# A change to a kernel

A Trainium2 kernel in raw Bass. Each change is traced through the code before it is run; then its result is given, and at the end why.

## The inputs

The reference program's inputs, by name, type and shape:

~~~text
x: float32 [6250, 512]
src: int32 [100000]
dst: int32 [100000]
node_vec1: float32 [6250, 1]
L0_gnn_W1: float32 [512, 8]
L0_gnn_b1: float32 [8]
L0_gnn_gamma: float32 [8]
L0_gnn_beta: float32 [8]
L0_gnn_W2: float32 [8, 512]
L0_gnn_b2: float32 [512]
L0_ffn_w_gate: float32 [1408, 512]
L0_ffn_w_up: float32 [1408, 512]
L0_ffn_w_down: float32 [512, 1408]
L1_gnn_alpha: float32 []
L1_gnn_W: float32 [512, 512]
L1_gnn_b: float32 [512]
L1_ffn_switch_w: float32 [16, 512]
L1_ffn_switch_b: float32 [16]
L1_ffn_expert_w: float32 [16, 512, 512]
L1_ffn_expert_b: float32 [16, 512]
~~~

## The kernel

This version passes the check below. Parts that the changes do not touch are left out, as marked.

~~~python
import concourse.bass as bass
from concourse import mybir
from contextlib import ExitStack
F32 = mybir.dt.float32
F32R = mybir.dt.float32r
BF16 = mybir.dt.bfloat16
F16 = mybir.dt.float16
I32 = mybir.dt.int32
I16 = mybir.dt.int16
U32 = mybir.dt.uint32
ALU = mybir.AluOpType
ACT = mybir.ActivationFunctionType
AX = mybir.AxisListType.X
ds = bass.ds
P = 128
N = 6250
D = 512
DK = D // P
NT = -(-N // P)
LAST = N - (NT - 1) * P
G = 7
E = 100000
EB = 7
EP = 112
C = EB * EP
U = 20
# ... lines 27 to 31 left out
CX = C + U - 1
BY_U = -(-(1 << 16) // U)
assert all(n * BY_U >> 16 == n // U for n in range(C + 2 * U))
Q = 7
# ... lines 36 to 56 left out
RING = 4
# ... lines 58 to 62 left out
H = 8
H3 = 3 * H
HX = 32
F = 1408
FB = F // P
NX = 16
CAP = int(1.2 * N / NX)
ET = -(-CAP // P)
XW = D + 4
FIRST = 64
EPS = 1e-5
# ... lines 74 to 76 left out
class Steps:
    def __init__(self, eng, sem):
        self.eng, self.sem, self.n, self.i, self.per = eng, sem, 0, None, 0
    def body(self, i, per, first=0):
# ... lines 81 to 84 left out
    def step(self, ins):
        ins.then_inc(self.sem, 1)
        if self.i is None:
            self.n += 1
            self.eng.wait_ge(self.sem, self.n)
        else:
            self.k += 1
            self.eng.wait_ge(self.sem, self.i * self.per + (self.start + self.k))
def bc(ap, shape):
    return ap.to_broadcast(list(shape))
def wait_alone(eng, sem, value, fence):
    eng.wait_ge(sem, value)
    eng.sem_inc(fence, 1)
def gather_units(nc, pool, table, srcT, msg, landed, msg_ready, first=0):
    def arrived(u):
        pool.wait_ge(landed[u % 2], ((u - first) // 2 + 1) * V * 16)
# ... lines 101 to 118 left out
def chunk_at(nc, first, b, k, size):
    at = nc.s_assert_within(first + b * U + k, 0, CX - size, skip_runtime_bounds_check_because=
                            "first + units * U <= CX, as block A computes the ranges")
    return ds(at, size)
def build_unit(nc, dve, c0, units, units_done, dstT, first, numbers, rel, onehot, msg, rest, mstage, split, related, ready, used, msg_ready):
    with dve.Fori(0, units) as b:
# ... lines 125 to 127 left out
        at = chunk_at(nc, c0, b, 0, U)
        hi, mid, lo = (mstage[:, :, j * H:(j + 1) * H] for j in range(3))
        nc.vector.tensor_copy(hi, msg[:, at, :]).then_inc(split, 1)
        dve.wait_ge(split, n * 3 + 1)
        nc.vector.tensor_tensor(rest[:], msg[:, at, :], hi, ALU.subtract).then_inc(split, 1)
# ... lines 133 to 136 left out
        nc.vector.tensor_scalar(rel, dstT[:, at], first, None, ALU.subtract).then_inc(related, 1)
        dve.wait_ge(related, n + 1)
        full = (P, U // 2, P, 2)
# ... lines 140 to 150 left out
def build_units_beside(nc, dve, t, ahead, units_done, room, ranges, firsts, dstT, numbers, rel, pairs, related, ready, used):
    c0, units = range_loaded(nc, dve, ahead)
    dve.reg_mov(room, 1)
    with dve.Fori(0, units) as b:
        n = built(nc, dve, units_done)
        dve.wait_ge(used, room_for(nc, dve, room))
        at = chunk_at(nc, c0, b, 0, U)
        nc.vector.tensor_scalar(rel, dstT[:, at], firsts[:, t:t + 1], None, ALU.subtract).then_inc(related, 1)
        dve.wait_ge(related, n + 1)
        full = (P, U // 2, P, 2)
# ... lines 161 to 165 left out
def stage_units_beside(nc, act, t, ahead, units_done, room, ranges, msg, mstage, staged, used, msg_ready):
    c0, units = range_loaded(nc, act, ahead)
    act.reg_mov(room, 1)
    with act.Fori(0, units) as b:
# ... lines 170 to 172 left out
        nc.scalar.copy(mstage[:], msg[:, chunk_at(nc, c0, b, 0, U), :]).then_inc(staged, 1)
# ... lines 174 to 176 left out
def sum_rows(nc, pe, t, ahead, units_done, ranges, mstage, identb, zerob, acc, pairs, ready, staged, used):
    _, units = range_loaded(nc, pe, ahead)
# ... lines 179 to 189 left out
def sum_columns(nc, pe, t, units_done, ranges, own, mstage, identb, zerob, acc, onehot, ready, used):
    _, units = tile_range(pe, ranges, t)
# ... lines 192 to 202 left out
        last = nc.tensor.matmul(acc[j * HX:(j + 1) * HX, :], zerob[:], identb[:], start=False, stop=True)
    return last
GROUPS = ((0, 1, 2, 3), (4, 5, 6))
def groups(loop, part):
    def run(steps, body, g):
        ks = GROUPS[g]
        for step, j in steps:
# ... lines 210 to 213 left out
    first = {(FB - 1, 0.5): [(part.prepare, 0)], (FB - 1, 2): [(part.build, 0)]}
# ... lines 215 to 271 left out
class Part:
    def __init__(self, gate=nothing, up=nothing, low=nothing, down=nothing, prepare=nothing, build=nothing, sums=nothing, layer1=nothing,
                 stats=nothing, scale=nothing, norm=nothing, turn=nothing, residual=nothing, stats_rows=nothing, scale_rows=nothing,
                 rows=nothing,
# ... lines 276 to 278 left out
        self.build, self.sums, self.layer1 = build, sums, layer1
        self.stats, self.scale, self.norm, self.turn = stats, scale, norm, turn
        self.residual, self.stats_rows, self.scale_rows, self.rows = residual, stats_rows, scale_rows, rows
        self.enter, self.leave = enter, leave
def program(nc, x, src, dst, node_vec, W1, b1, gamma, beta, W2, b2, w_gate, w_up, w_down,
            alpha, Wg, bg, switch_w, switch_b, expert_w, expert_b, out):
    with ExitStack() as whole:
        def sb(ctx, name, shape, dt):
            return ctx.enter_context(nc.sbuf_tensor(name, shape, dt))
        def pb(ctx, name, shape, dt):
            return ctx.enter_context(nc.psum_tensor(name, shape, dt))
        stage_sems = []
        def sem(name):
            stage_sems.append(nc.alloc_semaphore(name=name))
            return stage_sems[-1]
# ... lines 294 to 300 left out
        extremes = dram("extremes", (2, C), F32)
        lo_rows = dram("lo_rows", (C, P), BF16)
        hi_rows = dram("hi_rows", (C, P), BF16)
# ... lines 304 to 310 left out
        ident = sb(whole, "ident", [P, P], F32)
        identb = sb(whole, "identb", [P, P], BF16)
        iota = sb(whole, "iota", [P, P], F32)
        srcT = sb(whole, "srcT", [P, C], I32)
        dstT = sb(whole, "dstT", [P, DX], I16)
        ranges = sb(whole, "ranges", [1, NT + 1], I32)
        dinv = sb(whole, "dinv", [P, NT], F32)
# ... lines 318 to 322 left out
        convs = whole.enter_context(ExitStack())
        hid = sb(convs, "hid", [P, NT, H], F32)
        own3 = sb(convs, "own3", [P, 2 * HT, HX], BF16)
# ... lines 326 to 335 stand in the diff
            src_f = sb(ctx, "src_f", [EP, EB * P], F32)
            dst_f = sb(ctx, "dst_f", [EP, EB * P], F32)
            hi_i = sb(ctx, "hi_i", [EP, EB * P], I32)
            row_i = sb(ctx, "row_i", [EP, EB * P], I32)
# ... lines 340 to 342 left out
            lohi_i = sb(ctx, "lohi_i", [P, 3, C], I32)
            lo_b = sb(ctx, "lo_b", [P, C], BF16)
            hi_b = sb(ctx, "hi_b", [P, C], BF16)
            mm = sb(ctx, "mm", [EP, 2, EB], F32)
            pres = sb(ctx, "pres", [EP, 3, EB, NT], F32)
            cid = sb(ctx, "cid", [EP, 2, EB], F32)
            span = sb(ctx, "span", [EP, 2, NT], F32)
# ... lines 350 to 372 stand in the diff
            oh = sb(ctx, "oh", [P, HB, HP, NT, 2], BF16)
            number = sb(ctx, "number_a", [P, P, 2], BF16)
            pT = [pb(ctx, f"pT{i}", [P, D], F32) for i in range(2)]
# ... lines 376 to 385 stand in the diff
                EA = 96
                lists = ((dst, dst_em, "dst_in"), (src, src_em, "src_in"))
                for lst, em, done in lists:
                    sp.dma_start(em[0:EA, :], lst[0:EA * EB * P].rearrange("(p c) -> p c", p=EA)).then_inc(s[done], 16)
                sp.wait_ge(s["cleared"], 2)
                for lst, em, done in lists:
# ... lines 392 to 404 stand in the diff
                sp.wait_ge(s["span"], 1)
                sp.dma_start(extremes.rearrange("m (p b) -> p m b", p=EP), mm[:]).then_inc(s["ext_out"], 16)
                sp.wait_ge(s["ranges"], 1)
                sp.dma_start(lasts, row[0:1, 0, :]).then_inc(s["ext_out"], 16)
                sp.wait_ge(s["lows"], 1)
                sp.dma_start(lo_rows.rearrange("(p c) q -> p (c q)", p=EP), low_b[:]).then_inc(s["ext_out"], 16)
                sp.wait_ge(s["highs"], 1)
                sp.dma_start(hi_rows.rearrange("(p c) q -> p (c q)", p=EP), high_b[:]).then_inc(s["ext_out"], 16)
                sp.wait_ge(s["ext_out"], 64)
# ... lines 414 to 417 left out
            def _(pool):
                own = Steps(pool, s["pool"])
                own.step(nc.gpsimd.memset(ident[:], 0.0))
                own.step(nc.gpsimd.affine_select(out=ident[:], in_=ident[:], compare_op=ALU.not_equal, fill=1.0,
                                                 base=0, pattern=[[-1, P]], channel_multiplier=1))
# ... lines 423 to 428 stand in the diff
                               allow_small_or_imprecise_dtypes=True)
                nc.gpsimd.iota(cid[:, 1, :], [[-1, EB]], base=1000, channel_multiplier=-EB,
# ... lines 431 to 433 left out
                nc.gpsimd.memset(dstT[:, C:DX], FAR).then_inc(s["const"], 1)
                nc.gpsimd.iota(number[:], [[1, P], [0, 2]], base=0, channel_multiplier=0,
                               allow_small_or_imprecise_dtypes=True).then_inc(s["numbers"], 1)
# ... lines 437 to 468 stand in the diff
                    nc.vector.tensor_tensor(ol[:, n % HB], bc(number[:].unsqueeze(1), (P, HP, P, 2)), bc(lo_pairs, (P, HP, P, 2)),
                                            ALU.is_equal).then_inc(s["ol"], 1)
                    nc.vector.tensor_tensor(oh[:, n % HB], bc(number[:, 0:NT].unsqueeze(1), (P, HP, NT, 2)), bc(hi_pairs, (P, HP, NT, 2)),
                                            ALU.is_equal).then_inc(s["oh"], 1)
                def extreme_tiles():
                    own.step(nc.vector.tensor_single_scalar(hi_i[:], dst_em[:], 7, ALU.arith_shift_right))
                    own.step(nc.vector.tensor_copy(hi_f[:].rearrange("p a b -> p (a b)"), hi_i[:]))
                    own.step(nc.vector.tensor_reduce(mm[:, 0, :], hi_f[:], AX, ALU.min))
                    own.step(nc.vector.tensor_reduce(mm[:, 1, :], hi_f[:], AX, ALU.max))
                def spans():
                    full = (EP, EB, NT)
                    tiles = bc(iota[0:EP, 0:NT].unsqueeze(1), full)
                    own.step(nc.vector.tensor_tensor(pres[:, 0], bc(mm[:, 0, :].unsqueeze(2), full), tiles, ALU.is_le))
                    own.step(nc.vector.tensor_tensor(pres[:, 1], bc(mm[:, 1, :].unsqueeze(2), full), tiles, ALU.is_ge))
                    own.step(nc.vector.tensor_tensor(pres[:, 2], pres[:, 0], pres[:, 1], ALU.mult))
                    for j in range(2):
                        own.step(nc.vector.tensor_tensor(pres[:, 0], pres[:, 2], bc(cid[:, j, :].unsqueeze(2), full), ALU.mult))
                        own.step(nc.vector.tensor_reduce(span[:, j, :], pres[:, 0].rearrange("p e t -> p t e"), AX, ALU.max))
                    dve.sem_inc(s["span"], 1)
                def span_rows():
                    dve.wait_ge(s["span_ps"], 1)
                    nc.vector.tensor_reduce(spanr[:], pL[0][0:2 * NT, 0:EP], AX, ALU.max).then_inc(s["spanr"], 1)
                def tile_ranges():
# ... lines 492 to 494 left out
                    own.step(nc.vector.tensor_scalar(r[2], r[1], -1.0, 1000.0, ALU.mult, ALU.add))
                    own.step(nc.vector.tensor_scalar_min(r[2], r[2], float(C - 1)))
                    own.step(nc.vector.tensor_sub(r[3], r[0], r[2]))
                    own.step(nc.vector.tensor_scalar(r[3], r[3], 1.0, float(U - 1), ALU.max, ALU.add))
                    own.step(nc.vector.tensor_scalar_mul(r[3], r[3], float(BY_U)))
# ... lines 500 to 502 left out
                    own.step(nc.vector.scalar_tensor_tensor(r[4], r[5], float(UNITS), r[2], ALU.mult, ALU.add))
                    own.step(nc.vector.memset(ranges[0:1, NT:NT + 1], UNITS))
                    own.step(nc.vector.tensor_copy(ranges[0:1, 0:NT], r[4]))
                    dve.sem_inc(s["ranges"], 1)
                def source_rows():
                    dve.wait_ge(s["src_in"], 48)
                    own.step(nc.vector.tensor_single_scalar(hi_i[:], src_em[:], 7, ALU.arith_shift_right))
                    own.step(nc.vector.tensor_single_scalar(row_i[:], src_em[:], P - 1, ALU.bitwise_and))
                    nc.vector.scalar_tensor_tensor(src_f[:], row_i[:], float(NT), hi_i[:], ALU.mult, ALU.add).then_inc(s["lists_f"], 1)
                def low_ids():
                    own.step(nc.vector.tensor_single_scalar(hi_i[:], src_em[:], 2 * P - 1, ALU.bitwise_and))
                    own.step(nc.vector.tensor_copy(low_b[:], hi_i[:]))
                    dve.sem_inc(s["lows"], 1)
# ... lines 516 to 522 stand in the diff
                dve.wait_ge(s["cleared"], 2)
                dve.wait_ge(s["dst_in"], 48)
                nc.vector.tensor_copy(dst_f[:], dst_em[:]).then_inc(s["lists_f"], 1)
                turned_list(0)
                turned_list(1)
                dve.wait_ge(s["lists_used"], 2)
                own.step(nc.vector.tensor_copy(lohi_i[:, 0, :], dstT[:, 0:C]))
                own.step(nc.vector.tensor_single_scalar(lohi_i[:, 1, :], lohi_i[:, 0, :], P - 1, ALU.bitwise_and))
                own.step(nc.vector.tensor_single_scalar(lohi_i[:, 2, :], lohi_i[:, 0, :], 7, ALU.arith_shift_right))
                own.step(nc.vector.tensor_copy(lo_b[:], lohi_i[:, 1, :]))
# ... lines 533 to 564 stand in the diff
                own.step(nc.vector.tensor_scalar_max(invdeg[:], pD[:, 0:NT], 1.0))
                own.step(nc.vector.reciprocal(invdeg[:], invdeg[:]))
# ... lines 567 to 598 stand in the diff
            def _(pe):
                pe.wait_ge(s["const"], 1)
                def turn_list(j):
                    lst, b0, b1 = LISTS[j]
                    pe.wait_ge(s["lists_f"], lst + 1)
                    if j >= 2:
                        pe.wait_ge(s["lists_used"], j - 1)
                    for b in range(b0, b1):
                        last = nc.tensor.transpose(pL[j % 2][:, (b - b0) * EP:(b - b0 + 1) * EP],
                                                   (dst_f, src_f)[lst][:, b * P:(b + 1) * P], ident[0:EP, 0:EP])
# ... lines 609 to 612 left out
                def spans():
                    pe.wait_ge(s["span"], 1)
                    pe.wait_ge(s["lists_used"], 4)
                    nc.tensor.transpose(pL[0][0:2 * NT, 0:EP], span[:].rearrange("p a b -> p (a b)"),
                                        ident[0:EP, 0:EP]).then_inc(s["span_ps"], 1)
                def span_row():
# ... lines 619 to 659 stand in the diff
        wgu_lo = sb(ffn, "wgu_lo", [P, 2 * FB, DK // 2, P], F32R)
        wscale = sb(ffn, "wscale", [P, 2 * FB, DK // 2], F32)
        onehot = sb(ffn, "onehot", [P, U, P], BF16)
        mstage = sb(ffn, "mstage", [P, U, H3], BF16)
        next_stage()
        s = {n: sem("b_" + n) for n in (
            "numbered lanes ext_in fence small_in wq ps hi lo_done dve msg onehot used agg agg_used var std hid2 stored "
            "tail picked d_wq d_ps d_hi d_lo d_out evens odds blanked besides prod reduced parts far numbers related staged fetched".split())}
        w_in = [sem(f"b_w_in{j}") for j in range(2)]
        wd_in = sem("b_wd_in")
        lo_in = [sem(f"b_lo_in{j}") for j in range(LB)]
        hi_in = [sem(f"b_hi_in{j}") for j in range(LB)]
        landed = [sem(f"b_landed{h}") for h in range(2)]
        with ExitStack() as ctx:
# ... lines 674 to 678 left out
            var = sb(ctx, "bvar", [P, NT], F32)
            rstd = sb(ctx, "rstd", [P, NT], F32)
            nw = sb(ctx, "bnw", [P, NT], F32)
# ... lines 682 to 697 left out
            ext = sb(ctx, "ext", [1, 2, C], F32)
# ... lines 699 to 725 left out
            def _(sp):
# ... lines 727 to 770 left out
                sp.dma_start(hid2_rows.rearrange("(p t) f -> p t f", t=NT), hid[:]).then_inc(s["stored"], 16)
                sp.wait_ge(s["stored"], 16)
            @block.gpsimd
            def _(pool):
# ... lines 775 to 784 left out
                nc.gpsimd.memset(msg[:, C:CX, :], 0.0).then_inc(s["tail"], 1)
# ... lines 786 to 789 left out
            def _(dve):
                own = Steps(dve, s["dve"])
                def quantize(w, q, n):
                    full = (P, n, P)
                    scale = sc[:, 0, 0:n]
# ... lines 795 to 799 left out
                def wide(q):
                    j, at = q % 2, q // 2 + q % 2 * FB
# ... lines 802 to 811 left out
                def wide_rest(q):
                    j, at = q % 2, q // 2 + q % 2 * FB
# ... lines 814 to 817 left out
                def down(i):
                    dve.wait_ge(wd_in, (i + 1) * 16)
                    quantize(wdraw[:], [wdq[:], under_q[:]], FB)
                    nc.vector.tensor_tensor(wdq[:], wdq[:], bc(sc[:, 0, 0:FB].unsqueeze(2), (P, FB, P)), ALU.mult).then_inc(s["d_wq"], 1)
# ... lines 822 to 922 left out
                def reduce(t):
                    dve.wait_ge(s["agg"], t + 1)
                    nc.vector.tensor_reduce(agg[:, t, :], pW[:, t % 2, 0, 0:H3].rearrange("p (a f) -> p f a", f=H), AX, ALU.add).then_inc(s["agg_used"], 1)
# ... lines 926 to 935 left out
                full = (P, NT, H)
# ... lines 937 to 949 left out
                nc.vector.memset(sig[:], 0.0).then_inc(s["var"], 1)
                dve.wait_ge(s["std"], 1)
# ... lines 952 to 964 left out
            def _(act):
# ... lines 966 to 969 left out
                def down(i, m):
# ... lines 971 to 974 left out
                    nc.scalar.copy(wdT[:, 0, g, :], pW[:, m % 2, 0:g.stop - g.start, :]).then_inc(s["d_hi"], 1)
                def low(g):
# ... lines 977 to 979 left out
                    nc.scalar.activation(far[:], lo8[:, g % LB, :], ACT.Abs, bias=lanes[:, 0:1]).then_inc(s["far"], 1)
# ... lines 981 to 983 left out
                    nc.scalar.activation(beside[0:HT, g % AHEAD, :], hi8[:, g % LB, :], ACT.Abs, bias=lanes[0:HT, 0:1]).then_inc(s["besides"], 1)
                    act.wait_ge(s["far"], g + 1)
                    nc.scalar.activation(los[:, g % AHEAD, 0, :], far[:], ACT.Relu, bias=lanes[:, 2:3], scale=-1.0).then_inc(s["evens"], 1)
# ... lines 987 to 1008 left out
                act.wait_ge(s["var"], 1)
                nc.scalar.activation(rstd[:], var[:], ACT.Sqrt).then_inc(s["std"], 1)
            @block.tensor
            def _(pe):
# ... lines 1013 to 1069 left out
        s = {n: sem("c_" + n) for n in (
# ... lines 1071 to 1073 left out
        landed = [sem(f"c_landed{h}") for h in range(2)]
        lo_in = [sem(f"c_lo_in{j}") for j in range(LC)]
        hi_in = [sem(f"c_hi_in{j}") for j in range(LC)]
        x_in = [sem(f"c_x_in{k}") for k in range(G)]
        x2_out = [sem(f"c_x2_out{k}") for k in range(G)]
        row_out = [sem(f"c_row_out{j}") for j in range(2)]
        wd_in = [sem(f"c_wd_in{j}") for j in range(2)]
        with ExitStack() as ctx:
# ... lines 1082 to 1084 left out
            xn = sb(ctx, "xn", [P, 2, D], F32)
            turned = ExitStack()
            xT = [sb(turned, f"xT{g}", [P, 2, DK, len(ks) * P], F32R) for g, ks in enumerate(GROUPS)]
# ... lines 1088 to 1098 left out
            hT = sb(ctx, "hT", [P, 2, 2, 4 * P], F32R)
# ... lines 1100 to 1105 left out
            def part(name, *shape):
# ... lines 1107 to 1109 left out
                at = small[:, taken[0]:taken[0] + n]
# ... lines 1111 to 1117 left out
            st = part("statistics", 4, 6)
            mv = part("mean and variance", 2, 4, 2)
            var = part("variance", 2, 4)
            rs = part("scale and bias", 2, 4, 2)
# ... lines 1122 to 1151 left out
            def _(pool):
                nc.gpsimd.memset(msg[:, C:CX, :], 0.0).then_inc(s["tail"], 1)
# ... lines 1154 to 1165 left out
            def _(sp):
                def load_x(i, k):
                    last = isinstance(i, int) and i * G + k == NT - 1
                    rows = LAST if last else P
                    sp.dma_start(xr[0:rows, k, :], x[ds((i * G + k) * P, rows), :]).then_inc(x_in[k], 16)
# ... lines 1171 to 1179 left out
                full = (NT - 1) * P
                sp.wait_ge(s["nv_clear"], 1)
                for j in range(COLS):
                    for m in range(3):
                        at = j * HX + m * H
                        sp.dma_start(w2b[at:at + H, :], W2).then_inc(s["small_in"], 16)
# ... lines 1186 to 1189 left out
                sp.dma_start(nv[:, 0:NT - 1], node_vec[0:full, :].rearrange("(t p) a -> p (t a)", p=P)).then_inc(s["small_in"], 16)
                sp.dma_start(nv[0:LAST, NT - 1:NT], node_vec[full:N, :]).then_inc(s["small_in"], 16)
# ... lines 1192 to 1197 left out
                def rows(i, k, j):
# ... lines 1199 to 1213 left out
            def _(pe):
# ... lines 1215 to 1249 left out
                def layer1(i, k, j):
                    T = i * G + k
                    if opens(i, k):
                        wait_alone(pe, s["aggT"], T + 1, s["fence_pe"])
                    elif j == 0:
                        wait_alone(pe, s["aggT"], T + len(GROUPS[int(k >= 4)]), s["fence_pe"])
                    else:
                        wait_alone(pe, s["relu"], T, s["fence_pe"])
                    nc.tensor.matmul(layer_at(i, k), aggT[:, j, :], w2b[:], start=True, stop=True).then_inc(s["conv"], 1)
                def turn(i, k, j):
                    T = i * G + k
                    wait_alone(pe, s["xn"], T + 1, s["fence_pe"])
                    if not opens(i, k):
                        wait_alone(pe, s["xT_lo"], T + 1, s["fence_pe"])
                    into = turn_at(i, k)
                    for c in range(DK):
                        last = nc.tensor.transpose(into[:, c, :], xn[:, j % 2, c * P:(c + 1) * P], ident[:])
                    last.then_inc(s["xT_ps"], 1)
                def hidden(ps, g, f, which, e):
                    hi, lo = wgu_hi[:, which * FB + f], wgu_lo[:, which * FB + f]
                    x_hi, x_lo = xT[g][:, 0], xT[g][:, 1]
                    n = len(GROUPS[g]) * P
                    a, b = 2 * e, 2 * e + 1
                    terms = ((hi[:, a, :], x_hi[:, a, :]), (hi[:, a, :], x_lo[:, a, :]), (hi[:, b, :], x_hi[:, b, :]),
                             (hi[:, b, :], x_lo[:, b, :]), (lo[:, e, :], x_hi[:, b, :]))
                    for m, (w, v) in enumerate(terms):
                        last = nc.tensor.matmul(ps[:, 0:n], w, v, start=(m == 0), stop=(m == len(terms) - 1))
                    return last
# ... lines 1278 to 1306 left out
            def _(act):
# ... lines 1308 to 1329 left out
                def layer1(i, k, j):
                    T = i * G + k
                    act.wait_ge(s["conv"], T + 1)
                    if j >= 2:
                        act.wait_ge(s["x1"], T - 1)
                    elif not (isinstance(i, int) and i == 0 and k < 4):
                        act.wait_ge(s["row_lo"], T - j - (2 if k < 4 else 3))
                    nc.scalar.activation(xn[:, j % 2, :], layer_at(i, k), ACT.Relu, scale=dinv[:, ds(T, 1)]).then_inc(s["relu"], 1)
                def scale(i, g):
# ... lines 1339 to 1341 left out
                def norm(i, k, j):
                    T, g = i * G + k, int(k >= 4)
                    act.wait_ge(s["rs"], i * 2 + (g + 1))
                    if j >= 2:
                        act.wait_ge(s["xT_ps"], T - 1)
                    nc.scalar.activation(xn[:, j % 2, :], xr[:, k, :], ACT.Identity, bias=rs[:, 0, j, 1:2],
                                         scale=rs[:, 0, j, 0:1]).then_inc(s["xn"], 1)
                def turn(i, k, j):
                    T, g = i * G + k, int(k >= 4)
                    act.wait_ge(s["xT_ps"], T + 1)
                    nc.scalar.copy(xT[g][:, 0, :, j * P:(j + 1) * P], turn_at(i, k)).then_inc(s["xT_hi"], 1)
# ... lines 1353 to 1372 left out
                def rows(i, k, j):
# ... lines 1374 to 1378 left out
                    nc.scalar.activation(xn[:, j % 2, :], xr[:, k, :], ACT.Identity, bias=rs[:, 1, j, 1:2],
                                         scale=rs[:, 1, j, 0:1]).then_inc(s["xn2"], 1)
# ... lines 1381 to 1385 left out
            def _(dve):
# ... lines 1387 to 1427 left out
                def layer1(i, k, j):
                    T = i * G + k
                    if isinstance(i, int) and i == 0:
                        dve.wait_ge(s["small_in"], SMALL_IN)
                    dve.wait_ge(s["relu"], T + 1)
                    dve.wait_ge(x_in[k], (i + 1) * 16)
                    nc.vector.scalar_tensor_tensor(xr[:, k, :], xn[:, j % 2, :], nv[:, ds(T, 1)], xr[:, k, :],
                                                   ALU.mult, ALU.add).then_inc(s["x1"], 1)
                    if opens(i, k):
                        dve.wait_ge(s["x1"], T + 1)
                        own.step(nc.vector.bn_stats(st[:, j, :], xr[:, k, :]))
                def stats_of(g, m, ready, taken=False):
                    ks = GROUPS[g]
# ... lines 1441 to 1456 left out
                def stats(i, g):
# ... lines 1458 to 1460 left out
                def scale(i, g):
                    dve.wait_ge(s["std"], i * 2 + (g + 1))
                    scales_of(g, 0, s["rs"])
                def turn(i, k, j):
                    T, g = i * G + k, int(k >= 4)
                    dve.wait_ge(s["xT_hi"], T + 1)
                    nc.vector.tensor_tensor(xT[g][:, 1, :, j * P:(j + 1) * P], turn_at(i, k),
                                            xT[g][:, 0, :, j * P:(j + 1) * P].bitcast(F32), ALU.subtract).then_inc(s["xT_lo"], 1)
# ... lines 1469 to 1500 left out
                def rows(i, k, j):
# ... lines 1502 to 1525 left out
        with ExitStack() as ctx:
            sums_memory = ExitStack()
            agg = sb(sums_memory, "agg3", [P, NT, D], F32)
            rows = sb(sums_memory, "rows", [P, RING, Q, 2 * D], F16)
# ... lines 1530 to 1560 left out
            st = sb(ctx, "dst", [P, G, 6], F32)
            mv = sb(ctx, "dmv", [P, G, 2], F32)
# ... lines 1563 to 1730 left out
                def load(i, k):
                    T = i * G + k
                    wait_alone(sp, s["x3"], T + (FREE - 1), s["fence_sp"])
                    sp.dma_start(res[:, third_of(k), :], x2_rows[ds(T * P, P), :]).then_inc(s["loads"], 16)
                    wait_alone(sp, s["loads"], T * 16 + 16, s["loaded"])
# ... lines 1736 to 1854 left out
                def turn(i, k):
                    T = i * G + k
                    wait_alone(pe, s["xf"], T + 1, s["fence_pe"])
                    two = isinstance(i, int) and i == G - 1 and k > 0
                    wait_alone(pe, s["xT"], T + FREE - int(two), s["fence_pe"])
                    into, _ = turned_rows(i, k)
                    for c in range(DK):
                        last = nc.tensor.transpose(into[:, c, :], xf[:, k % 2, c * P:(c + 1) * P], ident[:])
                    last.then_inc(s["xT_ps"], 1)
# ... lines 1864 to 1948 left out
                act.sem_inc(s["cleared"], 1)
# ... lines 1950 to 1975 left out
                def norm(i, k):
                    T = i * G + k
                    act.wait_ge(s["rs"], i + 1)
                    wait_alone(act, s["xT_ps"], T + before(k), s["fence_act"])
                    nc.scalar.activation(xf[:, k % 2, :], agg_at(T), ACT.Identity, bias=scales_at(i)[:, 1, k:k + 1],
                                         scale=scales_at(i)[:, 0, k:k + 1]).then_inc(s["xf"], 1)
                def turn(i, k):
                    T = i * G + k
                    act.wait_ge(s["xT_ps"], T + (1 + FREE))
                    two = isinstance(i, int) and i == G - 1 and k > 0
                    act.wait_ge(s["logits"], T + FREE - int(two))
                    turned, into = turned_rows(i, k)
                    nc.scalar.copy(into, turned[:]).then_inc(s["xT"], 1)
# ... lines 1989 to 2134 left out
                    dve.sem_inc(s["var"], 1)
                def scales(i, _):
                    wait_alone(dve, s["std"], i + 1, s["fence_dve"])
                    rs = scales_at(i)
                    newton(nc, own, rs[:, 0, :], var[:], nw[:])
                    own.step(nc.vector.scalar_tensor_tensor(rs[:, 1, :], mv[:, :, 0], -1.0, rs[:, 0, :], ALU.mult, ALU.mult))
                    dve.sem_inc(s["rs"], 1)
# ... lines 2142 to 2263 left out
def newton(nc, own, r, v, t):
    own.step(nc.vector.reciprocal(r, r))
    own.step(nc.vector.tensor_mul(t, v, r))
    own.step(nc.vector.tensor_mul(t, t, r))
    own.step(nc.vector.tensor_scalar(t, t, -0.5, 1.5, ALU.mult, ALU.add))
    own.step(nc.vector.tensor_mul(r, r, t))
# ... lines 2270 to 2296 left out
~~~

## The check

Each version is built for the chip and then run in the instruction-level simulator with its race detector on. The run must end, and the outputs must be finite and agree with the reference within bounds. A version can fail by a data race, a semaphore race, a deadlock, NaN or inf, wrong values, a read of memory that it has not written, or a refusal by the build. The simulator fills memory that was never written with NaN and refuses most reads of bytes that still belong to an earlier tile.

## Change 1, to the kernel above

~~~diff
--- before.py
+++ after.py
@@ -326,10 +326,11 @@
         firsts = sb(convs, "firsts", [P, NT], F32)
         degroot = sb(convs, "degroot", [P, NT], F32)
         s = {n: sem("a_" + n) for n in (
-            "ext_out const cleared src_in dst_in w1_in stats xn xT_ps xT h_ps h_used "
+            "ext_out const cleared src_in dst_in w1_in xT_ps xT h_ps hT back_ps h_used squares colsum_ps colsum "
             "dve lists_f lists_ps lists_used lo_hi ol oh hist_used hist "
             "span var std degs degs_std span_ps spanr row_ps ranges lows highs numbers pool hid1 stored ".split())}
-        x_in = [[sem(f"a_x_in{j}_{k}") for k in range(G)] for j in range(2)]
+        XB = 3
+        x_in = [[sem(f"a_x_in{j}_{k}") for k in range(G)] for j in range(XB)]
         with ExitStack() as ctx:
             src_em = sb(ctx, "src_em", [EP, EB * P], I32)
             dst_em = sb(ctx, "dst_em", [EP, EB * P], I32)
@@ -350,23 +351,25 @@
             spanr = sb(ctx, "spanr", [2 * NT, 1], F32)
             row = sb(ctx, "row", [1, 8, NT], F32)
             rowi = sb(ctx, "rowi", [1, 3, NT], I32)
-            w1 = sb(ctx, "w1", [P, DK, H], F32)
-            xt = sb(ctx, "xt", [P, 2, G, D], F32)
-            st = sb(ctx, "st", [P, G, 6], F32)
+            w1 = sb(ctx, "w1", [P, DK, H + 1], F32)
+            one = sb(ctx, "one_a", [P, P], F32)
+            xt = sb(ctx, "xt", [P, XB, G, D], F32)
+            squares = sb(ctx, "squares", [P, NT], F32)
+            hT = sb(ctx, "hT_a", [H + 1, G * P], F32)
+            colsum = sb(ctx, "colsum", [P, H], F32)
             sig = sb(ctx, "sig", [P, 8], F32)
             zeros = sb(ctx, "azeros", [P, NT], BF16)
-            var = sb(ctx, "var", [P, 2, G], F32)
-            nw = sb(ctx, "nw", [P, G], F32)
+            var = sb(ctx, "var", [P, NT], F32)
             degs = sb(ctx, "degs", [P, NT], F32)
             nwd = sb(ctx, "nwd", [P, NT], F32)
-            mv = sb(ctx, "mv", [P, 2, G, 2], F32)
-            rs = sb(ctx, "rs", [P, 2, G, 2], F32)
+            rs = sb(ctx, "rs", [P, NT], F32)
             xT = sb(ctx, "xT", [P, 2, D], F32)
-            h1 = sb(ctx, "h1", [P, NT, H], F32)
+            h1 = sb(ctx, "h1", [P, NT, H + 1], F32)
+            centred = sb(ctx, "centred", [P, NT, H], F32)
             packed = sb(ctx, "packed", [P, NT, H3], BF16)
             hrest = sb(ctx, "hrest", [P, 2, NT * H], F32)
             HU = 14
-            HG = C // (G * HU)
+            UH = C // HU
             HB = 4
             HP = HU // 2
             ol = sb(ctx, "ol", [P, HB, HP, P, 2], BF16)
@@ -376,10 +379,12 @@
             pH = pb(ctx, "pH", [P, 512], F32)
             pD = pb(ctx, "pD", [P, 512], F32)
             pL = [pb(ctx, f"pL{i}", [P, 512], F32) for i in range(2)]
+            pHT = [pb(ctx, f"pHT{i}", [P, 512], F32) for i in range(2)]
             LISTS = [(lst, b, min(b + 4, EB)) for lst in range(2) for b in (0, 4)]
+            HALVES = (range(0, 4), range(4, G))
             block = ctx.enter_context(nc.Block())
             def hidden_at(i):
-                return pH[:, i % 2 * 64:i % 2 * 64 + G * H]
+                return pH[:, i % 2 * 64:i % 2 * 64 + G * (H + 1)]
             @block.sync
             def _(sp):
                 full = (EP - 1) * EB * P
@@ -392,13 +397,14 @@
                     sp.dma_start(em[EA:EP - 1, :], lst[EA * EB * P:full].rearrange("(p c) -> p c", p=EP - 1 - EA)).then_inc(s[done], 16)
                     sp.dma_start(em[EP - 1:EP, 0:E - full], lst[full:E].rearrange("(p c) -> p c", p=1)).then_inc(s[done], 16)
                 def load(i, k):
-                    if i >= 2:
-                        sp.wait_ge(s["xT_ps"], (i - 2) * G + k + 1)
+                    if i >= XB:
+                        sp.wait_ge(s["squares"], (i - XB) * G + k + 1)
                     rows = LAST if i * G + k == NT - 1 else P
-                    sp.dma_start(xt[0:rows, i % 2, k, :], x[(i * G + k) * P:(i * G + k) * P + rows, :]).then_inc(x_in[i % 2][k], 16)
-                for k in range(G):
+                    sp.dma_start(xt[0:rows, i % XB, k, :], x[(i * G + k) * P:(i * G + k) * P + rows, :]).then_inc(x_in[i % XB][k], 16)
+                load(0, 0)
+                sp.dma_start(w1[:, :, 0:H], W1.rearrange("(k p) h -> p k h", p=P)).then_inc(s["w1_in"], 16)
+                for k in range(1, G):
                     load(0, k)
-                sp.dma_start(w1[:], W1.rearrange("(k p) h -> p k h", p=P)).then_inc(s["w1_in"], 16)
                 for i in range(1, G):
                     for k in range(G):
                         load(i, k)
@@ -423,6 +429,8 @@
                 nc.gpsimd.tensor_copy(identb[:], ident[:])
                 nc.gpsimd.memset(zerob[:], 0.0)
                 nc.gpsimd.memset(zeros[:], 0.0)
+                nc.gpsimd.memset(one[:], 1.0)
+                nc.gpsimd.memset(w1[:, :, H:H + 1], -1.0 / D)
                 nc.gpsimd.iota(iota[:], [[1, P]], base=0, channel_multiplier=0,
                                allow_small_or_imprecise_dtypes=True)
                 nc.gpsimd.iota(cid[:, 0, :], [[1, EB]], base=1, channel_multiplier=EB,
@@ -437,32 +445,26 @@
             @block.vector
             def _(dve):
                 own = Steps(dve, s["dve"])
-                def statistics(i, ks):
-                    for k in ks:
-                        dve.wait_ge(x_in[i % 2][k], (i // 2 + 1) * 16)
-                        last = nc.vector.bn_stats(st[:, k, :], xt[:, i % 2, k, :])
-                    own.step(last)
-                def variance(i):
-                    if i >= 2:
-                        dve.wait_ge(s["xn"], (i - 1) * G)
-                    for k in range(G):
-                        last = nc.vector.bn_aggr(mv[:, i % 2, k, :], st[:, k, :])
-                    own.step(last)
-                    own.step(nc.vector.tensor_scalar_add(var[:, i % 2], mv[:, i % 2, :, 1], EPS))
+                def variances():
+                    dve.wait_ge(s["squares"], NT)
+                    own.step(nc.vector.tensor_scalar(var[:], squares[:], 1.0 / D, EPS, ALU.mult, ALU.add))
                     dve.sem_inc(s["var"], 1)
-                def scales(i):
-                    dve.wait_ge(s["std"], i + 1)
-                    newton(nc, own, rs[:, i % 2, :, 0], var[:, i % 2], nw[:])
-                    nc.vector.scalar_tensor_tensor(rs[:, i % 2, :, 1], mv[:, i % 2, :, 0], -1.0, rs[:, i % 2, :, 0],
-                                                   ALU.mult, ALU.mult).then_inc(s["stats"], 1)
+                def centre():
+                    dve.wait_ge(s["h_used"], G)
+                    dve.wait_ge(s["colsum"], 1)
+                    full = (P, NT, H)
+                    own.step(nc.vector.tensor_tensor(centred[:], bc(h1[:, :, H].unsqueeze(2), full), bc(colsum[:].unsqueeze(1), full), ALU.mult))
+                    own.step(nc.vector.tensor_tensor(centred[:], centred[:], h1[:, :, 0:H], ALU.add))
+                def scales():
+                    dve.wait_ge(s["std"], 1)
+                    newton(nc, own, rs[:], var[:], nwd[:])
                 def turned_list(j):
                     lst, b0, b1 = LISTS[j]
                     into = (dstT, srcT)[lst][:, 0:C].rearrange("q (p b) -> q b p", b=EB)
                     dve.wait_ge(s["lists_ps"], j + 1)
                     nc.vector.tensor_copy(into[:, b0:b1, :], pL[j % 2][:, 0:(b1 - b0) * EP].rearrange("q (b p) -> q b p", p=EP)
                                           ).then_inc(s["lists_used"], 1)
-                def histogram(i, m):
-                    n = i * HG + m
+                def histogram(n):
                     if n >= HB:
                         dve.wait_ge(s["hist_used"], n - HB + 1)
                     lo_pairs, hi_pairs = (ids_[:, n * HU:(n + 1) * HU].rearrange("p (g j) -> p g j", j=2).unsqueeze(2) for ids_ in (lo_b, hi_b))
@@ -516,7 +518,7 @@
                     own.step(nc.vector.tensor_single_scalar(hi_i[:], src_em[:], 8, ALU.arith_shift_right))
                     own.step(nc.vector.tensor_copy(high_b[:], hi_i[:]))
                     dve.sem_inc(s["highs"], 1)
-                first = {1: extreme_tiles, 2: lambda: turned_list(2), 3: lambda: turned_list(3), 4: spans, 6: span_rows, 7: tile_ranges}
+                first = {1: extreme_tiles, 2: lambda: turned_list(2), 3: lambda: turned_list(3), 4: spans, 6: span_rows, 7: tile_ranges, 8: low_ids}
                 nc.vector.memset(dst_em[96:EP, :], FAR).then_inc(s["cleared"], 1)
                 nc.vector.memset(src_em[96:EP, :], 0).then_inc(s["cleared"], 1)
                 dve.wait_ge(s["const"], 1)
@@ -533,32 +535,23 @@
                 own.step(nc.vector.tensor_copy(hi_b[:], lohi_i[:, 2, :]))
                 dve.wait_ge(s["numbers"], 1)
                 dve.sem_inc(s["lo_hi"], 1)
-                statistics(0, range(G))
-                variance(0)
-                for i in range(G):
-                    for m in range(HG):
-                        histogram(i, m)
-                        if i == 0 and m == 0:
-                            scales(0)
-                            source_rows()
-                        if i == 0 and m in first:
-                            first[m]()
-                        if i == 1 and m == 0:
-                            low_ids()
-                        if i + 1 < G:
-                            if m < 4:
-                                statistics(i + 1, range(2 * m, min(2 * m + 2, G)))
-                            if m == 4:
-                                variance(i + 1)
-                            if m == 6:
-                                scales(i + 1)
+                for n in range(UH):
+                    histogram(n)
+                    if n == 0:
+                        source_rows()
+                    if n in first:
+                        first[n]()
+                    if n == UH - 2:
+                        variances()
+                        centre()
+                scales()
                 dve.wait_ge(s["hist"], 1)
                 own.step(nc.vector.tensor_scalar_add(degs[:], pD[:, 0:NT], 1.0))
                 dve.sem_inc(s["degs"], 1)
                 dve.wait_ge(s["degs_std"], 1)
                 newton(nc, own, dinv[:], degs[:], nwd[:])
-                dve.wait_ge(s["h_used"], G)
-                own.step(nc.vector.tensor_tensor(hid[:], h1[:], bc(dinv[:].unsqueeze(2), (P, NT, H)), ALU.mult))
+                own.step(nc.vector.tensor_mul(rs[:], rs[:], dinv[:]))
+                own.step(nc.vector.tensor_tensor(hid[:], centred[:], bc(rs[:].unsqueeze(2), (P, NT, H)), ALU.mult))
                 split3(nc, own, packed, hid, hrest)
                 dve.sem_inc(s["hid1"], 1)
                 own.step(nc.vector.tensor_copy(own3[:, 0:NT, 0:H3], packed[:]))
@@ -567,32 +560,45 @@
                 own.step(nc.vector.tensor_mul(degroot[:], degs[:], dinv[:]))
             @block.scalar
             def _(act):
-                def std(i):
-                    act.wait_ge(s["var"], i + 1)
-                    nc.scalar.activation(rs[:, i % 2, :, 0], var[:, i % 2], ACT.Sqrt).then_inc(s["std"], 1)
-                def norm(i, k):
-                    act.wait_ge(s["stats"], i + 1)
-                    nc.scalar.activation(xt[:, i % 2, k, :], xt[:, i % 2, k, :], ACT.Identity,
-                                         bias=rs[:, i % 2, k, 1:2], scale=rs[:, i % 2, k, 0:1]).then_inc(s["xn"], 1)
-                std(0)
-                for i in range(G):
-                    if i == 0:
-                        norm(0, 0)
-                        norm(0, 1)
-                    for k in range(G):
-                        T = i * G + k
-                        act.wait_ge(s["xT_ps"], T + 1)
-                        if T >= 2:
-                            act.wait_ge(s["h_ps"], T - 1)
-                        nc.scalar.copy(xT[:, T % 2, :], pT[T % 2][:]).then_inc(s["xT"], 1)
-                        if k + 2 < G:
-                            norm(i, k + 2)
-                        elif i + 1 < G:
-                            norm(i + 1, k + 2 - G)
-                        if k == 3 and i + 1 < G:
-                            std(i + 1)
-                    act.wait_ge(s["h_ps"], i * G + G)
+                def turned(T):
+                    act.wait_ge(s["xT_ps"], T + 1)
+                    if T >= 2:
+                        act.wait_ge(s["h_ps"], T - 1)
+                    nc.scalar.copy(xT[:, T % 2, :], pT[T % 2][:]).then_inc(s["xT"], 1)
+                def hidden_rows(i, half):
+                    act.wait_ge(s["h_ps"], i * G + HALVES[half][-1] + 1)
+                    if i > 0:
+                        act.wait_ge(s["back_ps"], i)
+                    n = len(HALVES[half]) * P
+                    nc.scalar.copy(hT[:, HALVES[half][0] * P:HALVES[half][0] * P + n], pHT[half][0:H + 1, 0:n]).then_inc(s["hT"], 1)
+                def hidden(i):
+                    act.wait_ge(s["back_ps"], i + 1)
                     nc.scalar.copy(h1[:, i * G:(i + 1) * G, :].rearrange("p a b -> p (a b)"), hidden_at(i)).then_inc(s["h_used"], 1)
+                def square(T):
+                    i, k = T // G, T % G
+                    act.wait_ge(s["h_used"], i + 1)
+                    act.wait_ge(x_in[i % XB][k], (i // XB + 1) * 16)
+                    act.wait_ge(s["xT_ps"], T + 1)
+                    nc.scalar.activation(xt[:, i % XB, k, :], xt[:, i % XB, k, :], ACT.Square, bias=h1[:, T, H:H + 1], scale=1.0,
+                                         accum_out=squares[:, T:T + 1]).then_inc(s["squares"], 1)
+                act.wait_ge(s["colsum_ps"], 1)
+                nc.scalar.copy(colsum[:], pH[:, 128:128 + H]).then_inc(s["colsum"], 1)
+                for T in range(NT + 4):
+                    i, k = T // G, T % G
+                    if T < NT:
+                        turned(T)
+                    if k == 4 and i < G:
+                        hidden_rows(i, 0)
+                    if k == 1 and i > 0:
+                        hidden_rows(i - 1, 1)
+                    if k == 3 and i > 0:
+                        hidden(i - 1)
+                    if T >= G + 3:
+                        square(T - G - 3)
+                for T in range(NT - G + 1, NT):
+                    square(T)
+                act.wait_ge(s["var"], 1)
+                nc.scalar.activation(rs[:], var[:], ACT.Sqrt).then_inc(s["std"], 1)
                 act.wait_ge(s["degs"], 1)
                 nc.scalar.activation(dinv[:], degs[:], ACT.Sqrt).then_inc(s["degs_std"], 1)
             @block.tensor
@@ -619,41 +625,55 @@
                     pe.wait_ge(s["spanr"], 1)
                     nc.tensor.transpose(pL[1][0:1, 0:2 * NT], spanr[:], ident[0:2 * NT, 0:2 * NT]).then_inc(s["row_ps"], 1)
                 first = {1: lambda: turn_list(2), 2: lambda: turn_list(3), 4: spans, 6: span_row}
-                def turn(i, k):
-                    T = i * G + k
-                    pe.wait_ge(s["xn"], T + 1)
+                def column_sums():
+                    pe.wait_ge(s["w1_in"], 16)
+                    for c in range(DK):
+                        last = nc.tensor.matmul(pH[:, 128:128 + H], one[:], w1[:, c, 0:H], start=(c == 0), stop=(c == DK - 1))
+                    last.then_inc(s["colsum_ps"], 1)
+                def turn(T):
+                    i, k = T // G, T % G
+                    pe.wait_ge(x_in[i % XB][k], (i // XB + 1) * 16)
                     if T >= 2:
                         pe.wait_ge(s["xT"], T - 1)
                     for c in range(DK):
-                        last = nc.tensor.transpose(pT[T % 2][:, c * P:(c + 1) * P], xt[:, i % 2, k, c * P:(c + 1) * P], ident[:])
+                        last = nc.tensor.transpose(pT[T % 2][:, c * P:(c + 1) * P], xt[:, i % XB, k, c * P:(c + 1) * P], ident[:])
                     last.then_inc(s["xT_ps"], 1)
-                def layer1(i, k):
-                    T = i * G + k
-                    if k == 0 and i >= 2:
-                        pe.wait_ge(s["h_used"], i - 1)
-                    if T == 0:
-                        pe.wait_ge(s["w1_in"], 16)
+                def layer1(T):
+                    i, k = T // G, T % G
+                    half = int(k >= 4)
+                    if k in (0, 4) and i > 0:
+                        pe.wait_ge(s["hT"], i * 2 - 1 + half)
                     pe.wait_ge(s["xT"], T + 1)
+                    at = (k - HALVES[half][0]) * P
                     for c in range(DK):
-                        last = nc.tensor.matmul(hidden_at(i)[:, k * H:(k + 1) * H], xT[:, T % 2, c * P:(c + 1) * P], w1[:, c, :],
+                        last = nc.tensor.matmul(pHT[half][0:H + 1, at:at + P], w1[:, c, :], xT[:, T % 2, c * P:(c + 1) * P],
                                                 start=(c == 0), stop=(c == DK - 1))
                     last.then_inc(s["h_ps"], 1)
-                def histogram(i, m):
-                    n = i * HG + m
+                def turn_hidden(i):
+                    pe.wait_ge(s["hT"], i * 2 + 2)
+                    if i >= 2:
+                        pe.wait_ge(s["h_used"], i - 1)
+                    for k in range(G):
+                        last = nc.tensor.transpose(hidden_at(i)[:, k * (H + 1):(k + 1) * (H + 1)], hT[:, k * P:(k + 1) * P],
+                                                   ident[0:H + 1, 0:H + 1])
+                    last.then_inc(s["back_ps"], 1)
+                def histogram(n):
                     pe.wait_ge(s["ol"], n + 1)
                     pe.wait_ge(s["oh"], n + 1)
                     for c in range(HU):
                         last = nc.tensor.matmul(pD[:, 0:NT], ol[:, n % HB, c // 2, :, c % 2], oh[:, n % HB, c // 2, :, c % 2], start=False, stop=False)
                     last.then_inc(s["hist_used"], 1)
-                for i in range(G):
-                    for m in range(HG):
-                        histogram(i, m)
-                        if i == 0 and m in first:
-                            first[m]()
-                        if m < G:
-                            turn(i, m)
-                        if m > 0:
-                            layer1(i, m - 1)
+                column_sums()
+                for n in range(UH):
+                    histogram(n)
+                    if n in first:
+                        first[n]()
+                    if n < NT:
+                        turn(n)
+                    if 0 < n <= NT:
+                        layer1(n - 1)
+                    if n % G == 2 and G <= n < NT + G:
+                        turn_hidden(n // G - 1)
                 nc.tensor.matmul(pD[:, 0:NT], identb[:], zeros[:], start=False, stop=True).then_inc(s["hist"], 1)
         ffn = whole.enter_context(ExitStack())
         wgu_hi = sb(ffn, "wgu_hi", [P, 2 * FB, DK, P], F32R)
~~~

### Trace

1. The diff in order:
- Semaphores: `stats xn` go; `hT back_ps squares colsum_ps colsum` come. `x_in` becomes 3 x 7.
- Buffers: `w1` is 9 columns wide and `h1` is [P,49,9]. `xt` has three slots. New are `one`, `squares`, `hT` [9,896], `colsum` and `centred`. `var` and `rs` become [P,49]. `st`, `mv`, `nw` go. `UH` = 56.
- PSUM: two `pHT` tensors; `hidden_at` spans 63 columns.
- SP: `load` waits on `squares`, and the `w1` load moves behind `load(0,0)`.
- Pool: memsets of `one` and of `w1` column 8.
- DVE: `variances`, `centre` and `scales` replace the per-group statistics, and the histogram loop is flat.
- ACT: `turned`, `hidden_rows`, `hidden`, `square`, and a copy of `colsum`.
- PE: `column_sums`, `turn`, transposed `layer1`, `turn_hidden`.

2. Algebra. `layer1` puts w1.T @ xT, nine rows, into `pHT`. Row 8 is sum(x)·(-1/512) = -mean. `column_sums` multiplies an all-ones [128,128] by `w1[:, c, 0:H]` over four chunks, so every partition holds the column sums. `centred` = h1 + (-mean)·colsum, then times 1/std. `squares` sums (x-mean)² through `bias=h1[:, T, H:H + 1]`, and `1.0 / D, EPS` makes the variance. This equals normalising before the product. `rs` times `dinv` replaces the old scale.

3. First writers. `w1` columns 0..7 come from the DMA (`w1_in` 16, waited for in `column_sums`). Column 8 and `one` are Pool memsets ahead of the instruction with `then_inc(s["const"], 1)`. Each Q7 core takes its shares in order and that completion joins all eight, so `pe.wait_ge(s["const"], 1)` covers both. The DMA and the memset name different bytes. They are interleaved within one row, in whole float32 elements, which the detector does not confuse here.

4. PSUM. `pT` 2, `pH` 1, `pD` 1, `pL` 2, `pHT` 2: eight banks, exactly the memory. No other PSUM tensor is printed in this scope. In `pH`, even groups use 0..62, odd groups 64..126 and colsum 128..135: no overlap. `pHT[0]` takes k=0..3 at 0,128,256,384, ending at 512; `pHT[1]` takes three blocks, 384 columns. Each start matmul clears bits but leaves finished blocks' data, so the groups, run one after another, keep their sums.

5. PE/ACT tile ring. `turn(T)` waits `xT` >= T-1, so `pT[T%2]` has been copied by turned(T-2). `turned(T)` waits `xT_ps` >= T+1 and `h_ps` >= T-1, so layer1(T-2) has left `xT`. `layer1(T)` waits `xT` >= T+1. This holds from T=2 to 48.

6. `pHT` reuse. The `hT` increments come in the order (0,0) at ACT T=4, (0,1) at T=8, (1,0) at T=11. layer1(7) waits for 2-1+0 = 1, layer1(11) for 2, layer1(42) for 11 (group 5's first half), and layer1(46) for 12. Each value names the previous copy of the same half.

7. Does `turn_hidden` lock with ACT? On PE at n=9: turn(9), layer1(8), then turn_hidden(0) waits `hT` >= 2. ACT reaches hidden_rows(0,1) at T=8, needing `h_ps` 7 and nothing of turn_hidden. ACT T=10 runs turned(10). Its `xT_ps` 11 comes from PE n=10, after turn_hidden(0), which is already satisfiable. hidden(0) then has `back_ps` 1. hidden_rows(1,0) at T=11 waits `back_ps` 1, so `hT` is not overwritten under PE. The last trips: layer1(48) at n=49, hidden_rows(6,1) at ACT T=50 waiting `h_ps` 49, turn_hidden(6) at n=51 waiting 14, hidden(6) at T=52 waiting 7. All are met.

8. Bank sharing in `pH`: can turn_hidden(1) collide with ACT reading group 0? It waits `hT` 4, produced at ACT T=15; hidden(0) was issued at T=10, and ScalarE's queue is strict FIFO according to the Trainium skill's PSUM page. The completion of the T=15 copy comes after that read has been served. The `colsum` copy is older still. For i=2, `h_used` >= 1 adds a direct wait. The two new readers are therefore separated from PE's writes.

9. Squares. square(0) runs at T=10 right after hidden(0) and waits `h_used` 1; square(7) at T=17 after hidden(1). square(41) runs at T=51 with `h_used` 6, square(42) at T=52 right after hidden(6), then 43..48. Every T occurs once. Each waits `x_in` and `xT_ps` >= T+1, so the in-place write follows PE's read. The accumulator output goes to its own column; the ScalarE pages describe it as the free-dim sum.

10. Loads. load(3,0) waits `squares` >= 1 and is needed at PE n=21, while square(0) needs only progress to about n=10. load(6,6) waits 28: square(27) is at ACT T=37, against turn(48). On `x_in[0][0]`, waits of 16 by PE and ACT finish before square(0), and only after that can the increment towards 32 be issued. The values 16, 32, 48 belong to i=0, 3, 6.

11. Last tile. load(6,6) fills 106 rows. Rows 106..127 of slot 0 hold the squared values of tile 27: written, finite and ordered through `squares` 28. They reach only padding rows, such as those of `h1` and `hid`, and their size stays moderate.

12. DVE. After histogram(54), `variances` waits `squares` 49. Histogram(54) waited only for `hist_used` 51, and PE already has every histogram input through n=54, so it reaches n=51 and lets ACT finish. Then `var`, `centre` with `h_used` 7 and `colsum` 1, histogram(55), and `scales` on `std` 1. ACT waits for `var` only after square(48). No cycle. `centre`'s steps wait on their own semaphore. `nwd` is reused only after `newton` has stepped. `low_ids` at key 8 is the old i=1, m=0 place, n=8.

13. Early order: ACT opens on `colsum_ps`, which PE issues before histogram(0), and the `w1` DMA is second in the x sequence. PE's list steps at n=1, 2, 4, 6 still face DVE's at the same n; turn(2) needs only turned(0). No circle appears.

14. Operands: transpose of [9,128] with ident [9,9] gives [128,9]; fp32 throughout; GpSimd touches only SBUF. `xt` grows 14,336 bytes, and all growth comes to about 20 KB. The printed stage-A buffers sum to roughly 140 KB, so some room is likely, though the left-out allocations prevent a full total. The semaphores come to 60 for this stage.

15. Forecast: no fault found. The riskiest new access is the in-place `square` on `xt` beside PE's transpose and the next load, closed by `act.wait_ge(s["xT_ps"], T + 1)` and `sp.wait_ge(s["squares"], (i - XB) * G + k + 1)`. What remains is space, the exact eight banks, and the interleaved `w1` bytes. The version should pass.

Verdict before the run: it passes the check (chance of passing: 82 in 100).

### Result

The version failed with a data race.

~~~text
RaceCondition: Single-core race (core 0)
WRITE(hi_i) without proper synchronization with prior op READ(hi_i) which is DVE instruction #15, but this WRITE is only synchronized with DVE instructions through #14.
Prior Instruction I-201 : DVE TensorScalarPtr wait:S[a_dve]>=7 out=[dt.float32@src_f_set:[[896, 112], [1, 896]]] in=[dt.int32@row_i_set:[[896, 112], [1, 896]], 49, dt.int32@hi_i_set:[[896, 112], [1, 896]]] op0=AluOpType.mult reverse0=False op1=AluOpType.add reverse1=False apply_transpose=False is_tensor_scalar_addr=False is_scalar_tensor_tensor=True is_tensor_tensor_scan=False negate_second_output=False  update:S[a_lists_f]++1
Current Instruction I-204 : DVE TensorScalarPtr out=[dt.int32@hi_i_set:[[896, 112], [1, 896]]] in=[dt.int32@dst_em_set:[[896, 112], [1, 896]], 7] op0=AluOpType.arith_shift_right reverse0=False op1=AluOpType.bypass reverse1=False apply_transpose=False is_tensor_scalar_addr=False is_scalar_tensor_tensor=False is_tensor_tensor_scan=False negate_second_output=False  update:S[a_dve]++1
~~~

## Trying a fix

The message pairs I-201, the `src_f` instruction of `source_rows` (DVE #15, which reads `hi_i`), with I-204, the first write of `hi_i` in `extreme_tiles`. I-201 waits for `a_dve` 7: five steps before `histogram(0)`, two in `source_rows`. That covers DVE only through #14. I-201 increments `lists_f`, for which DVE never waits, and `histogram(1)` adds no wait. Before the change, `statistics(i + 1, range(2 * m, min(2 * m + 2, G)))` ended trip 0 with an `own.step` on an instruction behind the `src_f` one, so its completion ordered the read. Dropping that line exposed the hazard. A repair has to make DVE see `lists_f` at 2 before the write; the head of `extreme_tiles` places the wait at its need. The other printed rewrites of `hi_i` follow stepped readers.

~~~diff
--- before.py
+++ after.py
@@ -474,4 +474,5 @@
                                             ALU.is_equal).then_inc(s["oh"], 1)
                 def extreme_tiles():
+                    dve.wait_ge(s["lists_f"], 2)
                     own.step(nc.vector.tensor_single_scalar(hi_i[:], dst_em[:], 7, ALU.arith_shift_right))
                     own.step(nc.vector.tensor_copy(hi_f[:].rearrange("p a b -> p (a b)"), hi_i[:]))
~~~

`lists_f` gets 1 from the `dst_f` copy and 2 from the `src_f` instruction, both issued earlier on DVE, so the wait ends and orders the read of `hi_i` before its rewrite. It can close no circle and adds no memory. `low_ids` rewrites `hi_i` after stepped readers. The risk is a second fault behind this early one, in the squares, the shared `pH` bank or the numerical bounds, none of which the first run is shown to have reached. Chance of passing: 83 in 100.

The patched version passed the check.

The run confirms that the one added wait suffices for this check; the patched version was not run on a chip. The patch cures the fault: the wait orders the completed read before `hi_i` is written again, and no part of the change is given up. The words "has to make DVE see `lists_f` at 2" were too strict: a wait for the completion of a later DVE instruction, issued before the write, covers the read as well, as the step in `statistics` did. The word "never" about DVE and `lists_f` holds for the printed lines; some lines of `tile_ranges` are left out, but everything that DVE issues between the read and the write at fault is printed. The end of `source_rows` would serve too, but `histogram(1)` would then wait as well.

## Why change 1 failed

The rule comes from the message: a VectorE write needs a wait or an explicit drain that covers an earlier VectorE read of the same bytes, even though both are on one engine. Before the change a stepped instruction behind the read gave that cover as a side effect. On a chip harm is unlikely, not run: the Trainium skill's PSUM page calls the VectorE queue strict FIFO, and two instructions lie between. The stale-data measurements on the skill's VectorE page concern read-after-write, so they do not test this pair.

The trace in hindsight. Step 12 went wrong. It visited the new vector order, but checked only cycles, semaphore values, the steps inside `centre`, the reuse of `nwd` and the place of `low_ids`. It did not follow `hi_i` from `source_rows` into `extreme_tiles`. Step 1 recorded that `variances`, `centre` and `scales` replace the per-group statistics, yet no step listed the waits that left with them, and none mentions the removed `own.step(last)` in `statistics`, which had ordered more than `st`. Step 15 is false as a result: it finds no fault and forecasts a pass. Step 13 is false if its "same n" means one n for both engines: PE turns lists 2 and 3 at n=1 and 2, and DVE copies them at n=2 and 3. Its finding of no circle holds.

The counts in steps 4, 6, 10 and 12 hold: eight PSUM banks, `hT` values 1, 2, 11 and 12, `squares` 28 and `hist_used` 51. So do the 60 semaphores of step 14. The patched version passed with all of these unchanged.

To carry over. When a change removes or moves waits or stepped instructions in an engine's queue, look at each unstepped instruction before them, and find which remaining wait covers its reads and writes before the next conflicting access to the same bytes.
